# Tensor-engine lane: how its semaphore waits are issued, and the instruction groups that run on that lane

A Trainium2 kernel in raw Bass for eight cores, reviewed for correctness before it was run.

## The reference

~~~python
import numpy as np
import jax
import jax.numpy as jnp
def _softmax(x, axis=-1):
    return jax.nn.softmax(x, axis=axis)
def _gelu(x):
    return jax.nn.gelu(x, approximate=True)
def _silu(x):
    return jax.nn.silu(x)
def _sigmoid(x):
    return jax.nn.sigmoid(x)
def _layernorm(x, axis=-1, eps=1e-5):
    m = jnp.mean(x, axis=axis, keepdims=True)
    v = jnp.var(x, axis=axis, keepdims=True)
    return (x - m) / jnp.sqrt(v + eps)
def _scatter_add(tgt, idx, src, axis=0):
    return tgt.at[idx].add(src)
def _segment_sum(src, seg, n):
    return jax.ops.segment_sum(src, seg, n)
kernel_name = 'mk_seq_postln_d1_jaxref_1024_6555d8'
def setup_inputs(seed: int = 0):
    np.random.seed(seed)
    _w = jnp.asarray
    def _L0_attn_setup():
        import jax, jax.numpy as jnp
        import numpy as np
        B, S, D, H = (2, 2048, 1024, 16)
        HD = D // H
        key = jax.random.key(seed)
        k1, k2, k3 = jax.random.split(key, 3)
        x = jax.random.normal(k1, (B, S, D), dtype=jnp.float32)
        c_attn_kernel = 0.02 * jax.random.normal(k2, (3 * D, D), dtype=jnp.float32)
        c_attn_bias = jnp.zeros((3 * D,), dtype=jnp.float32)
        c_proj_kernel = 0.02 * jax.random.normal(k3, (D, D), dtype=jnp.float32)
        c_proj_bias = jnp.zeros((D,), dtype=jnp.float32)
        return {'hidden_states': x, 'c_attn_kernel': c_attn_kernel, 'c_attn_bias': c_attn_bias, 'c_proj_kernel': c_proj_kernel, 'c_proj_bias': c_proj_bias}
    _L0_attn_in = _L0_attn_setup()
    def _L0_ffn_setup():
        import jax, jax.numpy as jnp
        import numpy as np
        N_EMBD = 1024
        N_STATE = 4096
        key = jax.random.key(seed)
        k_x, k_w1, k_b1, k_w2, k_b2 = jax.random.split(key, 5)
        x = jax.random.normal(k_x, (4, 2048, N_EMBD), dtype=jnp.float32)
        w1 = jax.random.normal(k_w1, (N_EMBD, N_STATE), dtype=jnp.float32) * (1.0 / np.sqrt(N_EMBD))
        b1 = jax.random.normal(k_b1, (N_STATE,), dtype=jnp.float32) * 0.02
        w2 = jax.random.normal(k_w2, (N_STATE, N_EMBD), dtype=jnp.float32) * (1.0 / np.sqrt(N_STATE))
        b2 = jax.random.normal(k_b2, (N_EMBD,), dtype=jnp.float32) * 0.02
        return {'x': x, 'w1': w1, 'b1': b1, 'w2': w2, 'b2': b2}
    _L0_ffn_in = _L0_ffn_setup()
    _d = {
        "L0_attn_hidden_states": _L0_attn_in["hidden_states"],
        "L0_attn_c_attn_kernel": _L0_attn_in["c_attn_kernel"],
        "L0_attn_c_attn_bias": _L0_attn_in["c_attn_bias"],
        "L0_attn_c_proj_kernel": _L0_attn_in["c_proj_kernel"],
        "L0_attn_c_proj_bias": _L0_attn_in["c_proj_bias"],
        "L0_ffn_w1": _L0_ffn_in["w1"],
        "L0_ffn_b1": _L0_ffn_in["b1"],
        "L0_ffn_w2": _L0_ffn_in["w2"],
        "L0_ffn_b2": _L0_ffn_in["b2"],
    }
    _x0 = _d["L0_attn_hidden_states"]
    _d["L0_attn_hidden_states"] = jax.random.normal(jax.random.fold_in(jax.random.key(seed), 1), (8, 4096, 1024), dtype=_x0.dtype)
    del _x0
    return _d
def reference(L0_attn_hidden_states, L0_attn_c_attn_kernel, L0_attn_c_attn_bias, L0_attn_c_proj_kernel, L0_attn_c_proj_bias, L0_ffn_w1, L0_ffn_b1, L0_ffn_w2, L0_ffn_b2):
    def _L0_attn_ref(hidden_states, c_attn_kernel, c_attn_bias, c_proj_kernel, c_proj_bias):
        import jax, jax.numpy as jnp
        import numpy as np
        B, S, D, H = (2, 2048, 1024, 16)
        HD = D // H
        b, s, d = hidden_states.shape
        qkv = hidden_states @ c_attn_kernel.T + c_attn_bias
        q, k, v = jnp.split(qkv, 3, axis=2)
        q = q.reshape(b, s, H, HD)
        k = k.reshape(b, s, H, HD)
        v = v.reshape(b, s, H, HD)
        causal = jnp.tril(jnp.ones((s, s), dtype=bool))
        neg = jnp.finfo(jnp.float32).min
        bias = jnp.where(causal, 0.0, neg).astype(jnp.float32)
        scale = 1.0 / jnp.sqrt(jnp.float32(HD))
        scores = jnp.einsum('bqhd,bkhd->bhqk', q * scale, k) + bias
        attn_weights = jax.nn.softmax(scores, axis=-1)
        attn_output = jnp.einsum('bhqk,bkhd->bqhd', attn_weights, v)
        attn_output = attn_output.reshape(b, s, d)
        out = attn_output @ c_proj_kernel.T + c_proj_bias
        return out
    def _L0_ffn_ref(x, w1, b1, w2, b2):
        import jax, jax.numpy as jnp
        import numpy as np
        N_EMBD = 1024
        N_STATE = 4096
        h = jax.nn.gelu(jnp.einsum('bse,eh->bsh', x, w1) + b1, approximate=False)
        return jnp.einsum('bsh,he->bse', h, w2) + b2
    x = L0_attn_hidden_states
    x = _layernorm(x + _L0_attn_ref(x, L0_attn_c_attn_kernel, L0_attn_c_attn_bias, L0_attn_c_proj_kernel, L0_attn_c_proj_bias), axis=-1)
    x = _layernorm(x + _L0_ffn_ref(x, L0_ffn_w1, L0_ffn_b1, L0_ffn_w2, L0_ffn_b2), axis=-1)
    return x
~~~

## The kernel before

This version passed the check below.

~~~python
import numpy as np
import ml_dtypes
from collections import deque
import concourse.bass as bass
import concourse.mybir as mybir
from concourse.bass_utils import run_bass_kernel_spmd
F32 = mybir.dt.float32
BF16 = mybir.dt.bfloat16
AF = mybir.ActivationFunctionType
ALU = mybir.AluOpType
AX = mybir.AxisListType
S = 4096
D = 1024
FF = 4096
NPAIR = 8
NG = 8
QB = 512
NKT = 32
TB = 256
NP = 7
NB = S // TB
EPS = 1e-5
HB = 2 * S + 32 * 260
class Lane:
    def __init__(self, nc, eng, name):
        self.eng = eng
        self.sem = nc.alloc_semaphore("s_" + name)
        self.count = 0
        self.items = []
        self.fuse = name in ("act", "dve")
    def put(self, emit, *after, mark=True):
        if mark:
            self.count += 1
        self.items.append((emit, after, (self.sem, 1) if mark else None))
        return (self.sem, self.count) if mark else None
    def dma(self, slot, out, in_, *after):
        slot.value += 16
        self.items.append(
            (lambda e=self.eng: e.dma_start(out=out, in_=in_), after, (slot.sem, 16))
        )
        return (slot.sem, slot.value)
    def run(self):
        seen = {}
        for emit, after, inc in self.items:
            waits = {}
            for tok in after:
                if tok is None:
                    continue
                sem, val = tok
                if seen.get(sem, 0) >= val:
                    continue
                waits[sem] = max(waits.get(sem, 0), val)
            for sem, val in waits.items():
                seen[sem] = val
            todo = list(waits.items())
            held = todo.pop() if (todo and self.fuse) else None
            for sem, val in todo:
                self.eng.wait_ge(sem, val)
            done = emit()
            first, last = done if isinstance(done, tuple) else (done, done)
            if held is not None:
                first.wait_op(held[0], held[1], "sem-ge")
            if inc is not None:
                last.then_inc(inc[0], inc[1])
class Slot:
    def __init__(self, nc, name):
        self.sem = nc.alloc_semaphore("d_" + name)
        self.value = 0
def build_nc():
    nc = bass.Bass("TRN2", target_bir_lowering=False)
    def din(name, shape):
        return nc.dram_tensor(name, shape, F32, kind="ExternalInput").ap()
    x_d = din("x", [S, D])
    xb_d = din("xb", [NG, 128, 8 * QB])
    wqk_d = din("wqk", [NPAIR, 128, 2048])
    wv_d = din("wv", [4, 128, 2048])
    wp_d = din("wp", [D, D])
    w1_d = din("w1", [D, FF])
    w2_d = din("w2", [FF, D])
    bqk_d = din("bqk", [128, 16])
    bv_d = din("bv", [1, D])
    bp_d = din("bp", [1, D])
    b1_d = din("b1", [128, 32])
    b2_d = din("b2", [1, D])
    out_d = nc.dram_tensor("out", [S, D], F32, kind="ExternalOutput").ap()
    attn_d = nc.dram_tensor("attn_s", [128, NPAIR, S], BF16, kind="Internal").ap()
    idb_d = nc.inline_tensor(np.eye(128, dtype=np.float32).astype(ml_dtypes.bfloat16), "idb")
    tri = (np.arange(128)[None, :] >= np.arange(128)[:, None]).astype(np.float32)
    tri_d = nc.inline_tensor(tri.astype(ml_dtypes.bfloat16), "tri")
    def sb(name, cols, dt, parts=128):
        return nc.alloc_sbuf_tensor(name, [parts, cols], dt).ap()
    idb = sb("idb_s", 128, BF16)
    tri_s = sb("tri_s", 128, BF16)
    ones = sb("ones", 128, BF16)
    bqk = sb("bqk_s", 16, F32)
    b1 = sb("b1_s", 32, F32)
    stat = sb("stat", 512, F32)
    cb = sb("cb", 64, F32)
    lnst = sb("lnst", 256, F32)
    cexp = sb("cexp", 4, F32)
    rden = sb("rden", 16, F32)
    bvb = sb("bvb", D, F32)
    wpT = sb("wpT", 8 * 1024, BF16)
    bigA = sb("xT", 8 * S, BF16)
    bigB = sb("qkv", 2 * HB, BF16)
    bigC = sb("work", 27 * 1024, BF16)
    xT = bigA
    w1 = bigA
    q2 = [bigB[:, HB * i : HB * i + S] for i in range(2)]
    k2 = [bigB[:, HB * i + S : HB * i + 2 * S] for i in range(2)]
    va = [bigB[:, HB * i + 2 * S : HB * i + HB] for i in range(2)]
    w2 = [bigB[:, HB * (k // 16) + 1024 * (k % 16) : HB * (k // 16) + 1024 * (k % 16) + 1024]
          for k in range(32)]
    c_at = [0]
    def cut(cols, dt=BF16):
        n = cols * (2 if dt == F32 else 1)
        a = bigC[:, c_at[0] : c_at[0] + n]
        c_at[0] += n
        assert c_at[0] <= 27 * 1024, c_at[0]
        return a.bitcast(F32) if dt == F32 else a
    wqk = [cut(2048) for _ in range(2)]
    wv = [cut(2048) for _ in range(2)]
    pbuf = [cut(1024) for _ in range(NP)]
    attN = [cut(512) for _ in range(2)]
    attC = [cut(512) for _ in range(4)]
    sq = [cut(512) for _ in range(2)]
    work_end = c_at[0]
    c_at[0] = 0
    xbuf = [cut(2048, F32)]
    x2b = cut(2048)
    x2T = [cut(2048)]
    atb = [None, cut(2048)]
    x2T.append(cut(2048))
    xbuf.append(cut(2048, F32))
    c_at[0] = work_end
    atb[0] = cut(2048)
    b2b = cut(D, F32)
    xbuf.insert(1, cut(2048, F32))
    hbuf = [sq[i // 2][:, TB * (i % 2) : TB * (i % 2) + TB] for i in range(4)]
    bpb = bvb
    PS = nc.alloc_psum_tensor("ps", [128, 4096], F32).ap()
    def bank(i):
        return PS[:, 512 * i : 512 * i + 512]
    pe = Lane(nc, nc.tensor, "pe")
    act = Lane(nc, nc.scalar, "act")
    dve = Lane(nc, nc.vector, "dve")
    pool = Lane(nc, nc.gpsimd, "pool")
    sp = Lane(nc, nc.sync, "sp")
    t, v, sc, gp = nc.tensor, nc.vector, nc.scalar, nc.gpsimd
    slots = {}
    def slot(name):
        if name not in slots:
            slots[name] = Slot(nc, name)
        return slots[name]
    ld_x = [None] * NG
    ld_qk = {}
    ld_v = {}
    xTv = xT.rearrange("p (f g c) -> p f g c", f=8, g=NG)
    pool.dma(slot("wqk0"), wqk[0][:, 0:1024], wqk_d[0][:, 0:1024])
    first_x = []
    for f in range(0, 8, 2):
        first_x += [pool.dma(slot(f"x0_{f}"), xTv[:, f : f + 2, 0, :],
                             xb_d[0][:, QB * f : QB * f + 2 * QB].rearrange("p (f c) -> p f c", f=2)), None]
        if f == 2:
            ld_qk[0] = pool.dma(slot("wqk0b"), wqk[0][:, 1024:2048], wqk_d[0][:, 1024:2048])
    ld_q0 = (slots["wqk0"].sem, 16)
    ld_x[0] = first_x[6]
    ld_v[0] = pool.dma(slot("wv0"), wv[0], wv_d[0])
    for g in range(1, NG):
        ld_x[g] = pool.dma(slot(f"x{g}"), xTv[:, :, g, :],
                           xb_d[g].rearrange("p (f c) -> p f c", f=8))
        if g == 1:
            ld_qk[1] = pool.dma(slot("wqk1"), wqk[1], wqk_d[1])
    ld_v[1] = pool.dma(slot("wv1"), wv[1], wv_d[1])
    ld_wp = pool.dma(slot("wp"), wpT.rearrange("p (k c) -> p k c", k=8),
                     wp_d.rearrange("(k p) c -> p k c", p=128))
    ld_bqk = sp.dma(slot("bqk"), bqk, bqk_d, first_x[0])
    ld_tri = sp.dma(slot("tri"), tri_s, tri_d.ap())
    ld_bv = sp.dma(slot("bv"), bvb, bv_d.broadcast_to([128, D]), first_x[4])
    ld_idb = sp.dma(slot("idb"), idb, idb_d.ap())
    ld_b1 = sp.dma(slot("b1"), b1, b1_d)
    t_ones = dve.put(lambda: v.memset(ones, 1.0))
    t_va = [dve.put(lambda i=i: v.memset(
        va[i].rearrange("p (a c) -> p a c", c=65)[:, :, 64:65], 1.0)) for i in range(2)]
    t_cexp = dve.put(lambda: v.memset(cexp, -0.5))
    t_warm = dve.put(lambda: v.memset(sq[0], 0.0))
    def warm():
        for _ in range(30):
            r = t.matmul(bank(6), ones, sq[0], start=True, stop=True)
        return r
    pe.put(warm, t_warm, t_ones)
    gb_free = [None, None]
    gb_next = [0]
    gb_open = [False, False]
    def gbank(opens=False):
        i = gb_next[0]
        if gb_open[i]:
            i = 1 - i
        gb_next[0] = 1 - i
        gb_open[i] = opens
        return i
    t_qk = {}
    t_cb = {}
    t_v = {}
    wqk_done = {}
    wv_done = {}
    q2_done = {}
    va_done = {}
    sq_free = [None, None]
    sq_next = [0]
    t_rd = {}
    t_kmn = {}
    def qk_steps(p, qi, g):
        st = {}
        w = wqk[p % 2]
        def step(fc):
            def go():
                if fc == 0:
                    st["b"] = gbank(True)
                b = st["b"]
                last = fc == 7
                gb_open[b] = not last
                tok = pe.put(
                    lambda: t.matmul(
                        bank(4 + b),
                        w[:, 1024 * qi + 128 * fc : 1024 * qi + 128 * fc + 128],
                        xT[:, S * fc + QB * g : S * fc + QB * g + QB],
                        start=fc == 0, stop=last),
                    *((gb_free[b], ld_q0 if (p, qi) == (0, 0) else ld_qk[p], ld_x[g] if g else None)
                      if fc == 0 else ()),
                    *((first_x[fc],) if g == 0 else ()), mark=last)
                if last:
                    dst = (q2 if qi == 0 else k2)[p % 2][:, QB * g : QB * g + QB]
                    ev = dve.put(
                        lambda: v.tensor_scalar(
                            dst, bank(4 + b), bqk[:, 8 * qi + p : 8 * qi + p + 1], None, ALU.add),
                        tok, ld_bqk, q2_done.get(p - 2))
                    gb_free[b] = ev
                    t_qk[p, qi, g] = ev
                    wqk_done[p] = tok
            return go
        return [(1.0, step(fc)) for fc in range(8)]
    def norm_steps(p, qi, g):
        def square():
            i = sq_next[0]
            sq_next[0] = 1 - i
            src = (q2 if qi == 0 else k2)[p % 2][:, QB * g : QB * g + QB]
            tsq = dve.put(lambda: v.tensor_mul(sq[i], src, src), t_qk[p, qi, g], sq_free[i])
            st["i"], st["t"] = i, tsq
        def summed():
            i, b = st["i"], gbank()
            tok = pe.put(lambda: t.matmul(bank(4 + b), ones, sq[i], start=True, stop=True),
                         st["t"], t_ones, gb_free[b])
            sq_free[i] = tok
            c = 16 * p + 8 * qi + g
            ev = dve.put(lambda: v.reduce_max(stat[:, c : c + 1], bank(4 + b), axis=AX.X), tok)
            gb_free[b] = ev
            t_rd[p, qi, g] = ev
        st = {}
        return square, summed
    def bound(p, g):
        kc = 16 * p + 8 + g
        qc = 16 * p + g
        m = 128 + 8 * p + g
        if g == 0:
            t_kmn[p, g] = dve.put(
                lambda: v.tensor_scalar_mul(stat[:, m : m + 1], stat[:, kc : kc + 1], -0.0625),
                t_rd[p, 1, g])
        else:
            t_kmn[p, g] = dve.put(
                lambda: v.scalar_tensor_tensor(
                    stat[:, m : m + 1], stat[:, kc : kc + 1], -0.0625, stat[:, m - 1 : m],
                    ALU.mult, ALU.min),
                t_rd[p, 1, g], t_kmn[p, g - 1])
        t_cb[p, g] = dve.put(
            lambda: v.scalar_tensor_tensor(
                cb[:, 8 * p + g : 8 * p + g + 1], stat[:, qc : qc + 1], -0.0625,
                stat[:, m : m + 1], ALU.mult, ALU.add),
            t_kmn[p, g], t_rd[p, 0, g])
    def qk_block(p, g):
        sq0, sm0 = norm_steps(p, 0, g)
        sq1, sm1 = norm_steps(p, 1, g)
        def fin():
            sm1()
            bound(p, g)
        out = qk_steps(p, 0, g)
        out.append((0.0, sq0))
        kst = qk_steps(p, 1, g)
        out += kst[:6]
        out.append((1.0, sm0))
        out += kst[6:]
        out.append((0.0, sq1))
        return out, [(1.0, fin)]
    def v_steps(vp, a):
        st = {}
        w = wv[vp % 2]
        def step(h):
            def go():
                if h == 0:
                    st["b"] = gbank(True)
                b = st["b"]
                gb_open[b] = h < 3
                tok = None
                for fc in (2 * h, 2 * h + 1):
                    last = fc == 7
                    tok = pe.put(
                        lambda fc=fc, last=last: t.matmul(
                            bank(4 + b)[:, 0:256],
                            xT[:, S * fc + 128 * a : S * fc + 128 * a + 128],
                            w[:, 256 * fc : 256 * fc + 256],
                            start=fc == 0, stop=last),
                        *((gb_free[b], ld_v[vp], ld_x[a // 4]) if fc == 0 else ()), mark=last)
                if h == 3:
                    ev = dve.put(
                        lambda: v.tensor_tensor(
                            va[vp % 2].rearrange("p (a h c) -> p a h c", a=NKT, h=4)[:, a, :, 0:64],
                            bank(4 + b)[:, 0:256].rearrange("p (h c) -> p h c", h=4),
                            bvb[:, 256 * vp : 256 * vp + 256].rearrange("p (h c) -> p h c", h=4),
                            ALU.add),
                        tok, ld_bv, va_done.get(vp - 2))
                    gb_free[b] = ev
                    t_v[vp, a] = ev
                    wv_done[vp] = tok
            return go
        return [(1.0, step(h)) for h in range(4)]
    def joined(blocks):
        out, tail = [], []
        for work, nxt in blocks:
            out += work[:4] + tail + work[4:]
            tail = nxt
        return out + tail
    def qkv0(g):
        work, tail = qk_block(0, g)
        for a in range(4 * g, 4 * g + 4):
            vs = v_steps(0, a)
            if a == 4 * g:
                vs = vs[:2] + tail + vs[2:]
            work += vs
        return work
    def next_steps(p):
        out = []
        if p + 1 < NPAIR:
            out += joined([qk_block(p + 1, g) for g in range(NG)])
        tiles = {1: (1, 0, 32), 2: (2, 0, 16), 3: (2, 16, 32), 4: (3, 0, 16), 5: (3, 16, 32)}
        if p in tiles:
            vp, lo, hi = tiles[p]
            vs = [s for a in range(lo, hi) for s in v_steps(vp, a)]
            out = vs + out
        return out
    units = [(p, g, j) for p in range(NPAIR) for g in range(NG) for j in range(4 * g + 4)]
    NU = len(units)
    t_st = {}
    t_ex = {}
    t_pv = {}
    uev_tok = [None, None]
    pool_last = [None]
    attC_free = [None] * 4
    t_attn = {}
    def first_col(g, j):
        return max(0, 128 * (j - 4 * g))
    def put_scores(i):
        p, g, j = units[i]
        c0 = first_col(g, j)
        u = i % 2
        def go():
            a = b = None
            for h in range(2):
                b = t.matmul(
                    PS[:, 1024 * u + 512 * h + c0 : 1024 * u + 512 * h + 512],
                    k2[p % 2][64 * h : 64 * h + 64, 128 * j : 128 * j + 128],
                    q2[p % 2][64 * h : 64 * h + 64, QB * g + c0 : QB * g + QB],
                    start=True, stop=True)
                a = a or b
            return a, b
        t_st[i] = pe.put(go, t_ex.get(i - 2), t_qk[p, 0, g], t_qk[p, 1, g])
    def put_exp(i):
        p, g, j = units[i]
        c0 = first_col(g, j)
        u = i % 2
        pb = pbuf[i % NP].rearrange("p (h c) -> p h c", h=2)[:, :, c0:]
        ps = PS[:, 1024 * u : 1024 * u + 1024].rearrange("p (h c) -> p h c", h=2)[:, :, c0:]
        tok = act.put(
            lambda: sc.activation(pb, ps, AF.Exp, bias=cb[:, 8 * p + g : 8 * p + g + 1], scale=0.125),
            t_cb[p, g], t_pv.get(i - NP), t_st[i])
        t_ex[i] = tok
        if j < 4 * g:
            return tok
        def mask():
            a = b = None
            for h in range(2):
                q = pbuf[i % NP][:, 512 * h + c0 : 512 * h + c0 + 128]
                b = v.tensor_tensor(q, q, tri_s, ALU.mult)
                a = a or b
            return a, b
        return dve.put(mask, tok, ld_tri)
    t_p = {}
    turns = deque()
    attN_free = [None] * 2
    def put_values(i):
        p, g, j = units[i]
        last = j == 4 * g + 3
        w = va[(p // 2) % 2]
        def go():
            r = a = None
            for h in range(2):
                o = 260 * j + 65 * (2 * (p % 2) + h)
                for c in range(max(0, j - 4 * g), 4):
                    r = t.matmul(bank(6 + h)[:, 65 * c : 65 * c + 65],
                                 pbuf[i % NP][:, 512 * h + 128 * c : 512 * h + 128 * c + 128],
                                 w[:, o : o + 65], start=j == 0 and c == 0, stop=j == 4 * g + c,
                                 skip_group_check=True)
                    a = a or r
            return a, r
        t_pv[i] = pe.put(go, t_p[i], t_v[p // 2, j], *((uev_tok[0], *t_va) if j == 0 else ()))
        if last:
            q2_done[p] = va_done[p // 2] = t_pv[i]
            divide(p, g, t_pv[i])
            turns.append((i, p, g))
    def divide(p, g, tok):
        n = (NG * p + g) % 2
        acc = PS[:, 3072:4096].rearrange("p (h c) -> p h c", h=2)[:, :, 0:260].rearrange(
            "p h (q e) -> p h q e", q=4)
        r = rden[:, 8 * n : 8 * n + 8].rearrange("p (h q o) -> p h q o", h=2, q=4)
        rc = dve.put(lambda: v.reciprocal(r, acc[:, :, :, 64:65]), tok)
        uev_tok[0] = dve.put(
            lambda: v.tensor_tensor(attN[n].rearrange("p (q h e) -> p h q e", q=4, h=2),
                                    acc[:, :, :, 0:64], r.broadcast_to([128, 2, 4, 64]), ALU.mult),
            rc, attN_free[n])
    def turn_block(p, g):
        k = NG * p + g
        u = gbank()
        pb = bank(4 + u).bitcast(BF16)
        done = uev_tok[0]
        def go():
            r = a = None
            for c in range(4):
                r = t.transpose(pb[:, 128 * c : 128 * c + 128], attN[k % 2][:, 128 * c : 128 * c + 128], idb)
                a = a or r
            return a, r
        attN_free[k % 2] = tok = pe.put(go, done, gb_free[u], ld_idb)
        gb_free[u] = ev = dve.put(lambda: v.tensor_copy(attC[k % 4], pb[:, 0:512]), tok, attC_free[k % 4])
        t_attn[p, g] = attC_free[k % 4] = sp.dma(
            slot(f"at{k % 4}"), attn_d[:, p, QB * g : QB * g + QB], attC[k % 4], ev)
    ld_w1 = []
    ld_w2 = []
    def load_w1():
        for f in range(8):
            ld_w1.append(pool.dma(
                slot(f"w1_{f}"), w1[:, FF * f : FF * f + FF], w1_d[128 * f : 128 * f + 128, :],
                wqk_done[NPAIR - 1], wv_done[3], ld_w1[f - 2] if f > 1 else None))
    def load_w2(lo, hi, *after):
        for c in range(lo, hi):
            ld_w2.append(pool.dma(
                slot(f"w2_{c}"), bigB[:, HB * (c // 8) + 2048 * (c % 8) : HB * (c // 8) + 2048 * (c % 8) + 2048]
                .rearrange("p (k c) -> p k c", k=2),
                w2_d[256 * c : 256 * c + 256, :].rearrange("(k p) c -> p k c", p=128),
                (ld_w1 + ld_w2)[-3], *after))
    ld_vec = {}
    block_mem = [None, (), ()]
    t_x = {}
    t_at = {}
    st_out = {}
    t_atfree = {}
    t_xT = {}
    x2T_free = {}
    def load_x(b):
        n = b % 3
        if b == 0:
            ld_vec["bp"] = sp.dma(slot("bp"), bpb, bp_d.broadcast_to([128, D]), t_v[3, NKT - 1])
            ld_vec["b2"] = sp.dma(slot("b2"), b2b, b2_d.broadcast_to([128, D]), va_done[2])
            block_mem[0] = (wqk_done[NPAIR - 1], wqk_done[NPAIR - 2], wv_done[2], wv_done[3])
        t_x[b] = sp.dma(slot(f"xr{n}"), xbuf[n].rearrange("p (c f) -> p c f", c=2),
                        x_d[TB * b : TB * b + TB, :].rearrange("(c p) f -> p c f", p=128),
                        st_out.get(b - 3), *(block_mem[n] if b < 3 else ()))
    def load_at(b):
        t_at[b] = sp.dma(slot(f"ar{b % 2}"), atb[b % 2].rearrange("p (k c) -> p k c", k=8),
                         attn_d[:, :, TB * b : TB * b + TB],
                         t_attn[NPAIR - 1, b // 2], t_attn[NPAIR - 2, b // 2], t_atfree.get(b - 2),
                         *((end_pe,) if b == 1 else ()))
    def load_block(b):
        if b < NB:
            load_x(b)
            load_at(b)
    pj_free = [None, None]
    pj_next = [0]
    t_y = {}
    t_pre = {}
    t_x2 = {}
    t_x2b = {}
    x2b_free = [None, None]
    def add_bias(b):
        n = b % 3
        for c in range(2):
            pool_last[0] = t_pre[b, c] = pool.put(
                lambda c=c: gp.tensor_tensor(
                    xbuf[n][:, 1024 * c : 1024 * c + 1024], xbuf[n][:, 1024 * c : 1024 * c + 1024],
                    bpb, ALU.add),
                t_x[b], ld_vec["bp"], pool_last[0])
    def norm_of(b, c, which, after):
        n = b % 3
        o = 64 * which + 32 * c
        y = xbuf[n][:, 1024 * c : 1024 * c + 1024]
        bs = [dve.put(lambda h=h: v.bn_stats(lnst[:, o + 6 * h : o + 6 * h + 6],
                                             y[:, 512 * h : 512 * h + 512]), after[h]) for h in range(2)]
        ag = dve.put(lambda: v.bn_aggr(lnst[:, o + 12 : o + 14], lnst[:, o : o + 12]), *bs)
        ve = dve.put(lambda: v.tensor_scalar_add(lnst[:, o + 14 : o + 15], lnst[:, o + 13 : o + 14], EPS), ag)
        pool_last[0] = rs = pool.put(lambda: gp.tensor_tensor(lnst[:, o + 16 : o + 17], lnst[:, o + 14 : o + 15],
                                               cexp[:, 0:1], ALU.pow), ve, t_cexp, pool_last[0])
        nm = dve.put(lambda: v.scalar_tensor_tensor(
            lnst[:, o + 17 : o + 18], lnst[:, o + 12 : o + 13], -1.0, lnst[:, o + 16 : o + 17],
            ALU.mult, ALU.mult), rs)
        return lnst[:, o + 16 : o + 17], lnst[:, o + 17 : o + 18], nm
    def proj_steps(b, early=False):
        n = b % 3
        out = []
        for c in range(2):
            for oh in range(2):
                st = {}
                def step(k, c=c, oh=oh, st=st):
                    def go():
                        if k == 0:
                            if early:
                                st["b"] = gbank(True)
                            else:
                                st["b"] = pj_next[0]
                                pj_next[0] = 1 - pj_next[0]
                        u = st["b"]
                        if early:
                            gb_open[u] = k < 7
                        out_bank, held = (bank(4 + u), gb_free) if early else (bank(6 + u), pj_free)
                        tok = pe.put(
                            lambda: t.matmul(
                                out_bank, atb[b % 2][:, 256 * k + 128 * c : 256 * k + 128 * c + 128],
                                wpT[:, 1024 * k + 512 * oh : 1024 * k + 512 * oh + 512],
                                start=k == 0, stop=k == 7),
                            *((held[u], t_at[b], ld_wp) if k == 0 else ()), mark=k == 7)
                        if k == 7:
                            y = xbuf[n][:, 1024 * c + 512 * oh : 1024 * c + 512 * oh + 512]
                            held[u] = t_y[b, c, oh] = dve.put(
                                lambda: v.tensor_tensor(y, out_bank, y, ALU.add), tok, t_pre[b, c])
                            t_atfree[b] = tok
                            if oh == 1:
                                norm1(b, c)
                    return go
                out += [(1.0, step(k)) for k in range(8)]
        return out
    def norm1(b, c):
        n = b % 3
        scl, sft, nm = norm_of(b, c, 0, [t_y[b, c, 0], t_y[b, c, 1]])
        y = xbuf[n][:, 1024 * c : 1024 * c + 1024]
        t_x2b[b, c] = dve.put(
            lambda: v.tensor_scalar(x2b[:, 1024 * c : 1024 * c + 1024], y, scl, sft, ALU.mult, ALU.add),
            nm, x2b_free[c])
        aff = dve.put(lambda: v.tensor_scalar(y, y, scl, sft, ALU.mult, ALU.add), nm, t_x2b[b, c])
        pool_last[0] = t_x2[b, c] = pool.put(
            lambda: gp.tensor_tensor(y, y, b2b, ALU.add), aff, ld_vec["b2"], pool_last[0])
    def turn_steps(b, early=False):
        out = []
        for c in range(2):
            def go(c=c):
                if early:
                    u = gbank()
                    pb, held = bank(4 + u).bitcast(BF16), gb_free
                else:
                    u = pj_next[0]
                    pj_next[0] = 1 - u
                    pb, held = bank(6 + u).bitcast(BF16), pj_free
                def turns():
                    r = a = None
                    for f in range(8):
                        r = t.transpose(pb[:, 128 * f : 128 * f + 128],
                                        x2b[:, 1024 * c + 128 * f : 1024 * c + 128 * f + 128], idb)
                        a = a or r
                    return a, r
                tok = pe.put(turns, t_x2b[b, c], held[u], ld_idb)
                x2b_free[c] = tok
                held[u] = t_xT[b, c] = dve.put(
                    lambda: v.tensor_copy(
                        x2T[b % 2].rearrange("p (f c) -> p f c", f=8)[:, :, 128 * c : 128 * c + 128],
                        pb.rearrange("p (f c) -> p f c", f=8)),
                    tok, x2T_free.get(b - 2))
            out.append((2.0, go))
        return out
    for c, go in qkv0(0):
        go()
    fill = deque()
    credit = [0.0]
    rate = [0.0]
    def run_fill(all_=False):
        while fill and (all_ or credit[0] >= fill[0][0]):
            c, go = fill.popleft()
            credit[0] -= c
            go()
        if all_ or not fill:
            credit[0] = 0.0
    waiting = deque()
    put_scores(0)
    for i, (p, g, j) in enumerate(units):
        if j == 0:
            if p == 0:
                run_fill(all_=True)
                if g + 1 < NG:
                    fill.extend(qkv0(g + 1))
                    rate[0] = 34.0 / (4 * g + 3)
                else:
                    fill.extend(next_steps(0))
                    rate[0] = sum(c for c, _ in fill) / 28.0
            elif g == 0:
                run_fill(all_=True)
                if p + 1 < NPAIR and p + 1 not in ld_qk:
                    ld_qk[p + 1] = pool.dma(slot(f"wqk{(p + 1) % 2}"), wqk[(p + 1) % 2], wqk_d[p + 1],
                                            wqk_done[p - 1])
                if p in (2, 4):
                    vp = p // 2 + 1
                    ld_v[vp] = pool.dma(slot(f"wv{vp % 2}"), wv[vp % 2], wv_d[vp], wv_done[vp - 2])
                fill.extend(next_steps(p))
                rate[0] = sum(c for c, _ in fill) / 138.0
            if p == NPAIR - 1 and g == 0:
                load_x(0)
                load_x(1)
                add_bias(0)
                load_w1()
            if p == NPAIR - 1 and g == 1:
                load_w2(0, 8, q2_done[NPAIR - 2])
            if p == NPAIR - 1 and g == 3:
                load_at(0)
            if p == NPAIR - 1 and g == 6:
                fill.extend(proj_steps(0, True) + [(10.0, lambda: None)] + turn_steps(0, True))
                rate[0] = 0.9
        if p == 0 and g == NG - 1 and j == 28:
            run_fill(all_=True)
        if i + 1 < NU:
            if units[i + 1][0] != p:
                run_fill(all_=True)
            elif p == 0 and units[i + 1][1] != g:
                run_fill(all_=True)
            put_scores(i + 1)
        t_p[i] = put_exp(i)
        credit[0] += rate[0]
        run_fill()
        waiting.append(i)
        hold = 3 if units[waiting[0]][2] == 0 and i + 1 < NU else 2
        while waiting and i - waiting[0] >= hold:
            put_values(waiting.popleft())
            hold = 2
        while turns and i - turns[0][0] >= 5:
            turn_block(*turns.popleft()[1:])
    while waiting:
        put_values(waiting.popleft())
    while turns:
        turn_block(*turns.popleft()[1:])
    end_pe = t_pv[NU - 1]
    end_turn = attN_free[(NPAIR * NG - 1) % 2]
    block_mem[2] = (end_pe, end_turn)
    load_at(1)
    load_w2(8, 16, end_pe, t_at[1])
    load_block(2)
    add_bias(1)
    pj_free[0] = pj_free[1] = uev_tok[0]
    f1_free = [gb_free[0], gb_free[1]]
    t_f1 = {}
    t_h = {}
    h_free = [None] * 4
    f2_free = [None] * 4
    f2_free[0] = f2_free[1] = t_ex[NU - 2]
    f2_free[2] = f2_free[3] = t_ex[NU - 1]
    def put_f1(ui):
        b, hc = divmod(ui, 32)
        def go():
            r = a = None
            for f in range(8):
                r = t.matmul(bank(4 + ui % 2)[:, 0:TB],
                             w1[:, FF * f + 128 * hc : FF * f + 128 * hc + 128],
                             x2T[b % 2][:, TB * f : TB * f + TB], start=f == 0, stop=f == 7)
                a = a or r
            return a, r
        t_f1[ui] = pe.put(go, f1_free[ui % 2], t_xT[b, 0], t_xT[b, 1], *(ld_w1 if ui == 0 else ()))
        x2T_free[b] = t_f1[ui]
        f1_free[ui % 2] = t_h[ui] = act.put(
            lambda: sc.activation(hbuf[ui % 4], bank(4 + ui % 2)[:, 0:TB], AF.Gelu, bias=b1[:, hc : hc + 1]),
            t_f1[ui], h_free[ui % 4], ld_b1)
    def put_f2(ui):
        b, hc = divmod(ui, 32)
        def go():
            r = a = None
            for c in range(2):
                for oh in range(2):
                    r = t.matmul(bank(2 * c + oh), hbuf[ui % 4][:, 128 * c : 128 * c + 128],
                                 w2[hc][:, 512 * oh : 512 * oh + 512],
                                 start=hc == 0, stop=hc == 31)
                    a = a or r
            return a, r
        tok = pe.put(go, t_h[ui], ld_w2[hc // 2], *(f2_free if hc == 0 else ()))
        h_free[ui % 4] = tok
        return tok
    def finish(b, tok):
        n = b % 3
        sts = []
        for c in range(2):
            ys = []
            for oh in range(2):
                y = xbuf[n][:, 1024 * c + 512 * oh : 1024 * c + 512 * oh + 512]
                f2_free[2 * c + oh] = dve.put(
                    lambda c=c, oh=oh, y=y: v.tensor_tensor(y, bank(2 * c + oh), y, ALU.add),
                    tok, t_x2[b, c])
                ys.append(f2_free[2 * c + oh])
            sts.append(ys)
        fin = []
        for c in range(2):
            scl, sft, nm = norm_of(b, c, 1, sts[c])
            y = xbuf[n][:, 1024 * c : 1024 * c + 1024]
            fin.append(dve.put(
                lambda y=y, scl=scl, sft=sft: v.tensor_scalar(y, y, scl, sft, ALU.mult, ALU.add), nm))
        st_out[b] = sp.dma(slot(f"st{n}"), out_d[TB * b : TB * b + TB, :].rearrange("(c p) f -> p c f", p=128),
                           xbuf[n].rearrange("p (c f) -> p c f", c=2), *fin)
    extra = deque()
    credit = 0.0
    put_f1(0)
    put_f1(1)
    for ui in range(32 * NB):
        b, hc = divmod(ui, 32)
        if hc == (4 if b == 0 else 0) and b + 1 < NB:
            extra.extend(proj_steps(b + 1))
        if hc == 20 and b + 1 < NB:
            extra.extend(turn_steps(b + 1))
        if hc == 2 and b + 2 < NB:
            add_bias(b + 2)
        credit += 2.0
        while extra and credit >= extra[0][0]:
            c, go = extra.popleft()
            credit -= c
            go()
        if not extra:
            credit = 0.0
        tok = put_f2(ui)
        if ui + 2 < 32 * NB:
            put_f1(ui + 2)
        if hc == 31:
            finish(b, tok)
            load_block(b + 3)
    for name, s_ in slots.items():
        if name.startswith("st"):
            sp.items.append((lambda: None, ((s_.sem, s_.value),), None))
    with nc.Block() as blk:
        @blk.tensor
        def _(eng):
            pe.run()
        @blk.scalar
        def _(eng):
            act.run()
        @blk.vector
        def _(eng):
            dve.run()
        @blk.gpsimd
        def _(eng):
            pool.run()
        @blk.sync
        def _(eng):
            sp.run()
    return nc
def make_in_maps(inputs, n_cores=8):
    x = np.ascontiguousarray(inputs["L0_attn_hidden_states"])
    wqkv = np.asarray(inputs["L0_attn_c_attn_kernel"])
    bqkv = np.asarray(inputs["L0_attn_c_attn_bias"])
    c = np.ascontiguousarray
    shared = {
        "wqk": c(wqkv[: 2 * D].reshape(2, 8, 128, 8, 128).transpose(1, 4, 0, 3, 2)).reshape(8, 128, 2048),
        "wv": c(wqkv[2 * D :].reshape(4, 256, 8, 128).transpose(0, 3, 2, 1)).reshape(4, 128, 2048),
        "wp": c(np.asarray(inputs["L0_attn_c_proj_kernel"]).T),
        "w1": c(inputs["L0_ffn_w1"]),
        "w2": c(inputs["L0_ffn_w2"]),
        "bqk": c(bqkv[: 2 * D].reshape(16, 128).T),
        "bv": c(bqkv[2 * D :]).reshape(1, D),
        "bp": c(inputs["L0_attn_c_proj_bias"]).reshape(1, D),
        "b1": c(np.asarray(inputs["L0_ffn_b1"]).reshape(32, 128).T),
        "b2": c(inputs["L0_ffn_b2"]).reshape(1, D),
    }
    maps = []
    for i in range(n_cores):
        xb = c(x[i].reshape(NG, QB, 8, 128).transpose(0, 3, 2, 1)).reshape(NG, 128, 8 * QB)
        maps.append(dict(shared, x=c(x[i]), xb=xb))
    return maps
def kernel(**inputs):
    n_cores = 8
    nc = build_nc()
    in_maps = make_in_maps(inputs, n_cores)
    res = run_bass_kernel_spmd(nc, in_maps, core_ids=list(range(n_cores)))
    return np.stack([r["out"] for r in res.results], axis=0)
~~~

## The change

The change extends wait fusion, already used by the scalar and vector lanes, to the tensor lane. The last outstanding wait of each queued item is attached with `wait_op` to the item's first instruction, instead of being issued as a separate `wait_ge`. This removes a standalone wait instruction in front of most matmul groups, so the tensor queue should see fewer gaps. Emit functions that issue several matmuls return a pair of first and last instruction, so that the wait goes on the first and the increment on the last.

~~~diff
--- before.py
+++ after.py
@@ -26,9 +26,9 @@
         self.eng = eng
         self.sem = nc.alloc_semaphore("s_" + name)
         self.count = 0
         self.items = []
-        self.fuse = name in ("act", "dve")
+        self.fuse = name in ("act", "dve", "pe")
     def put(self, emit, *after, mark=True):
         if mark:
             self.count += 1
         self.items.append((emit, after, (self.sem, 1) if mark else None))
~~~

## The check

The check is the build for the chip, then a run in the instruction-level simulator with its race detector on. The run must end, and the outputs must be finite and agree with the reference within bounds. The ways it can end:

A. it passes
B. a data race: two accesses to the same memory (SBUF, PSUM or DRAM) that nothing orders, a PSUM bank conflict among them
C. a semaphore race: a wait that different increments can meet, or an increment or clear that is not ordered with a wait and can change what the wait sees
D. deadlock or hang: instructions wait on each other for ever, whether the build finds the cycle, the simulator stops, or the run times out
E. NaN or inf turns up in an output or on the way
F. wrong values: finite, but they differ from the reference by more than the check allows
G. a read of memory that was never written or still holds another tile's data, or an access out of bounds
H. the build refuses the kernel: no space, an operand or instruction that the hardware rules do not allow, or a check of the builder such as low-precision accumulation
I. the chip stops the program with an error

## The review, before the run

**What the flag changes.** With `fuse` true, `held = todo.pop()` withholds one wait. The rest become `wait_ge` calls before `emit()`. The withheld wait is attached afterwards by `first.wait_op(...)`, where `first, last = done if isinstance(done, tuple) else (done, done)`. An emitter is therefore safe only if it issues one instruction or returns `(first, last)`. Every tensor-lane emitter now depends on that.

**Emitters on the tensor lane.**
- `qk_steps`, `summed`, `v_steps` and `proj_steps` issue one matmul per `put` and return it. Safe.
- `put_scores` returns `a, b` with `a = a or b`, so `a` is the first matmul. Safe.
- `put_values`, `turn_block`, `turns` in `turn_steps`, `put_f1` and `put_f2` return `a, r` the same way. Safe.
- `warm` loops `for _ in range(30)`, rebinding `r` each time, and ends with `return r`. This is the 30th matmul alone, not a pair.

**Working out `warm`.** It is queued by `pe.put(warm, t_warm, t_ones)`. The vector lane's first marks are:
- `t_ones` = 1
- the two `t_va` memsets = 2 and 3
- `t_cexp` = 4
- `t_warm` = 5

Both tokens name the vector semaphore, so `waits` collapses to one entry, `s_dve >= 5`. `todo` has length one, `held` takes it, and no `wait_ge` is issued. `emit()` then queues 30 matmuls, and `first` is the last of them. The wait for 5 lands on matmul 30, and matmuls 1 to 29 carry no wait at all.

It is the first item on the tensor lane, so nothing earlier orders those 29. They read `ones` as the stationary operand and `sq[0]` as the moving operand. Meanwhile the vector engine runs `v.memset(ones, 1.0)` and `v.memset(sq[0], 0.0)`. The vector memsets wait for nothing, and the tensor engine's first increment comes only after matmul 30, so neither direction is ordered.

The overlap is also real in time. A cold 512-column matmul issues about every 427 ns according to the Trainium skill's page "TensorE: Matmul & The Clock Gate", so 29 take several µs, even as the clock warms. All five memsets should finish well within that. In the earlier version, a `wait_ge` ahead of the loop covered all 30.

**Which symptom comes first.** The numerical damage is dead. Matmul 30 has `start=True` and rewrites all of `bank(6)` from valid operands, and `put_values` later restarts that bank with `start=j == 0 and c == 0`. Final outputs would probably be right, so a value comparison would not catch it.

The early matmuls do read SBUF that still holds the simulator's NaN fill. An uninitialised-read or NaN check could fire if it runs before the detector sees the memset. The unordered write against read on `ones` and `sq[0]` is the more likely first report.

**Other points checked.**
- `seen` is marked before the wait is attached. Matmul 30 does hold the wait, and later tensor items follow it in program order, so skipping `s_dve <= 5` later is sound.
- Items with several semaphores, such as `put_f2` at `hc == 0`, keep explicit waits for all but one, and the fused one sits on the true first matmul.
- Increment counts are unchanged. Every marked item still raises `s_pe` once, on its last instruction, so no deadlock or semaphore ambiguity is added.
- Matmul shapes, PSUM banks, SBUF layout and all DMA slots are untouched.
- Vector and scalar emitters already ran fused. `mask` returns a pair, and the others are single instructions.

**Least trusted place:** `warm` and its `return r`, under a rule that reads a lone return as both first and last instruction.

Chances: A 5%, B 75%, C 1%, D 1%, E 7%, F 1%, G 8%, H 2%, I 0%.

Forecast: B

## The result

The version failed with a data race.

~~~text
RaceCondition: Single-core race (core 0)
WRITE(ones) without proper synchronization with prior op READ(ones) which is PE instruction #1, but this WRITE is only synchronized with PE instructions through #0.
Prior Instruction I-46 :  PE Matmult out=[dt.float32@ps_set+3072:[[4096, 128], [1, 512]]] in=[dt.bfloat16@work_set+18432:[[27648, 128], [1, 512]], dt.bfloat16@ones_set:[[128, 128], [1, 128]]] start_tensor_calc=True stop_tensor_calc=True tile_size=(128, 128) tile_position=(0, 0) 
Current Instruction I-21957 : DVE Memset out=[dt.bfloat16@ones_set:[[128, 128], [1, 128]]] mode=Const constant=16256  update:S[s_dve]++1
~~~

## The repair

A later version passed the same check. Against the failing version:

~~~diff
--- before.py
+++ after.py
@@ -185,9 +185,11 @@
     t_cexp = dve.put(lambda: v.memset(cexp, -0.5))
     t_warm = dve.put(lambda: v.memset(sq[0], 0.0))
     def warm():
+        a = None
         for _ in range(30):
             r = t.matmul(bank(6), ones, sq[0], start=True, stop=True)
-        return r
+            a = a or r
+        return a, r
     pe.put(warm, t_warm, t_ones)
     gb_free = [None, None]
     gb_next = [0]
~~~

## Why

The fault is the meeting of two places. The change adds `"pe"` to `self.fuse = name in ("act", "dve", "pe")`. The older emitter `warm` issues 30 matmuls and ends with `return r`, which is only the last of them.

`Lane.run` treats a lone return as both ends of a group: `first, last = done if isinstance(done, tuple) else (done, done)`. The withheld wait is then attached by `first.wait_op(held[0], held[1], "sem-ge")`. For `warm`, `first` is matmul 30.

The item is queued by `pe.put(warm, t_warm, t_ones)`. Both tokens carry the vector semaphore, with values 5 and 1, so `waits` holds a single entry with value 5. `todo.pop()` takes that entry and the `wait_ge` loop has nothing left to issue. Matmuls 1 to 29 start with no wait, and no earlier tensor item could cover for them, since `warm` is the first item on the lane.

The tool message fits this operand by operand:
- The prior instruction writes `ps_set+3072`, which is `bank(6)` (512 × 6).
- It reads `work_set+18432`. Adding up the `cut` calls before `sq` gives 4096 + 4096 + 7168 + 1024 + 2048 = 18432, so this is `sq[0]`.
- Its other input is `ones`. Only `warm` combines these three.
- The current instruction is a memset of `ones` with constant 16256, the bf16 pattern of 1.0. That is `v.memset(ones, 1.0)`, the first vector item.

The read is "PE instruction #1", and the write is "only synchronized with PE instructions through #0", that is, with none. The detector saw the matmul's read first and the memset's write after it, with nothing between them. The vector memset carries no wait, so only the tensor-side wait could have ordered the pair.

In the earlier version the same `return r` did no harm. The tensor lane was not fused, so the wait was issued by `wait_ge` before `emit()` and stood ahead of all 30 matmuls.

The repair sets `a = None`, keeps the first matmul with `a = a or r`, and returns `a, r`. The wait for `s_dve` at 5 now sits on matmul 1, and the increment stays on matmul 30. The other 29 follow matmul 1 in the tensor queue, so all the reads come after both memsets. This is a real cure: the missing order is restored and nothing is hidden from the detector. Every changed line of the repair belongs to it. The fused flag stays on, so fusion on the tensor lane was not itself the fault.

The evidence does not settle some points. The message names only `ones`. By the code, `sq[0]` has the same unordered memset against the same reads, but the run stopped before reporting it. Whether the simulator would also have objected to unwritten or NaN operands, and whether the final values would have agreed with the reference, was not run.

## On a chip

The missing order is real on a chip too: the Trainium skill's "Trainium Architecture — The Big Picture" states that engines run in parallel and synchronise only through semaphores, so the early matmuls could read whatever `ones` and `sq[0]` held. By the code the output should survive, because no instruction reads the warm-up result in `bank(6)` before `put_values` restarts that bank with `start=j == 0 and c == 0`. That was not run on hardware.

## The review in hindsight

The review was right about the cause, the place and the letter. The deciding step was to treat the flag as a new contract on every tensor emitter and go through them one by one, which left `warm` as the only one that issues several instructions and returns one.

The second step that mattered was collapsing the tokens: "Both tokens name the vector semaphore, so `waits` collapses to one entry". Without that count, one could have assumed that an explicit `wait_ge` still guarded the loop. Items with several semaphores do keep explicit waits, but for all except one of them.

It also separated symptom from damage. It saw that the `bank(6)` result is overwritten, so wrong values were unlikely, and it put the race on `ones` and `sq[0]` ahead of an uninitialised read. The tool reported `ones`.

## What to carry to other kernels

When a helper starts attaching a wait to the first instruction of a group, go through every emitter on that lane and check that it returns the true first instruction as well as the last. A loop that returns only its final instruction leaves all the earlier ones without the attached wait. Count how many separate semaphores the item waits on: if the tokens collapse to one, no standalone wait remains, and if there are several, the attached one still does not cover the earlier instructions of such a loop. Give warm-up or dummy work the same scrutiny, since its reads race like any others even when its result is thrown away.
